# A change to a kernel

A Trainium2 kernel in raw Bass. Each change is traced through the code before it is run; then its result is given, and at the end why.

## The inputs

From the reference program:

~~~python
kernel_name = 'mk_seq_preln_d1_jaxref_r4_6a69b6'
~~~

The reference program's inputs, by name, type and shape:

~~~text
L0_attn_x: float32 [2, 1024, 512]
L0_attn_w_qkv: float32 [512, 1536]
L0_attn_w_out: float32 [512, 512]
L0_attn_decay_param: float32 [16]
L0_ffn_gate_w: float32 [512, 8]
L0_ffn_w_gate: float32 [8, 512, 352]
L0_ffn_w_up: float32 [8, 512, 352]
L0_ffn_w_down: float32 [8, 352, 512]
L0_ffn_sw_gate: float32 [512, 704]
L0_ffn_sw_up: float32 [512, 704]
L0_ffn_sw_down: float32 [704, 512]
~~~

## The kernel

This version passes the check below. Parts that the changes do not touch are left out, as marked.

~~~python
from contextlib import ExitStack
import concourse.bass as bass
from concourse import mybir
P = 128
F32 = mybir.dt.float32
F32R = mybir.dt.float32r
F16 = mybir.dt.float16
BF16 = mybir.dt.bfloat16
I32 = mybir.dt.int32
U32 = mybir.dt.uint32
ALU = mybir.AluOpType
ACT = mybir.ActivationFunctionType
# ... lines 13 to 18 left out
def preln_decay_attention_moe(nc, x, w_qkv, w_out, decay, gate_w, w_gate, w_up, w_down,
                              sw_gate, sw_up, sw_down, out):
    B, S, D = x.shape
    T = B * S
    HEADS = decay.shape[0]
    DH = D // HEADS
    E, _, F = w_gate.shape
    KC = D // P
    NT = T // P
    BLK = 512
    TPB = BLK // P
    NB = T // BLK
    BPS = S // BLK
    HALVES = sw_gate.shape[1] // F
    assert HALVES == 2 and NT % 4 == 0 and D == BLK
# ... lines 34 to 43 stand in the diff
    PAIRS = E // 2
    SIDE = JOBS // PAIRS
    PAIR_AT = 5
    assert JOBS == 36 and PAIRS == 4
    is_pair = lambda r: r % SIDE == PAIR_AT
    pair_of = lambda r: r // SIDE
    JW = JOBS
# ... lines 51 to 54 left out
    with ExitStack() as ctx:
        def sb(name, shape, dt=F32, stack=ctx):
            return stack.enter_context(nc.sbuf_tensor(name, shape, dt))
        def psum(name, shape, dt=F32, stack=ctx):
            return stack.enter_context(nc.psum_tensor(name, shape, dt))
        def sem(name):
            return ctx.enter_context(nc.semaphore(name))
        ident = sb("ident", [P, P])
        GU = KC * F
        DN = FC * D
# ... lines 65 to 68 left out
        squares = sb("squares", [P, DN], BF16, apart)
        apart.close()
        xg_even = sb("xg_even", [P, 2 * KC, P], F16)
# ... lines 72 to 74 left out
        SETS = E + 1
# ... lines 76 to 78 left out
        scale = sb("scale", [P, SETS, 3])
# ... lines 80 to 90 left out
        silu_scale = sb("silu_scale", [P, SETS])
        hid_scale = sb("hid_scale", [P, SETS])
        y_scale = sb("y_scale", [P, SETS])
        x_in = sb("x_in", [P, 2, D])
        xT = x_in[:, :, :].bitcast(F16).rearrange("p b (c q) -> p b c q", q=P)
# ... lines 96 to 127 left out
        whole = ExitStack()
# ... lines 129 to 138 left out
        attn.close()
        moe = ExitStack()
# ... lines 141 to 150 stand in the diff
        zeros = msb("zeros", [P, D // 8])
        iota_e = msb("iota_e", [P, E])
# ... lines 153 to 197 left out
        GROUP = 4
# ... lines 199 to 211 left out
        job_silu = msb("job_silu", [P, JW])
        job_hid = msb("job_hid", [P, JW])
# ... lines 214 to 217 left out
        RING = 5
        ring = [psum(f"ring{i}", [P, BLK], stack=pa) for i in range(RING)]
        ps_den = psum("ps_den", [P, BLK], stack=pa)
        ps_gate = psum("ps_gate", [P, 512], stack=pa)
# ... lines 222 to 233 stand in the diff
            phik_s kv_s sk_s skv_s carry_s phiq_s qk_s num_s den_mm den_max rden_s ex_mm a_s ah_s
            al_s out_mm xr0 xr1 x2_s stat2 var2 veps2 rstd2_s shift2_s norm2_s hi2_s xn2_s xg0 xg1 gw_sq_s gw_mm gw_set
# ... lines 236 to 242 stand in the diff
        chunks = range(KC)
        ps_rank, ps_acc = ps_rt[:, 0:2 * P], ps_rt[:, 2 * P:2 * P + 3 * JW]
        DOWN_DMAS = 4
        FIRST_TABLE = 5
        RANK_UNIT = 5
        LAST_TABLE = FIRST_TABLE + TOPK * NT // 4 - 1
        table_choices = lambda u: [m for m in (2 * (u - 2 * FIRST_TABLE), 2 * (u - 2 * FIRST_TABLE) + 1)
# ... lines 250 to 258 left out
        shared_done = [shared[:, at:at + raw.shape[1]].bitcast(F16) for at, raw in zip(shared_at, shared_raw)]
        assert shared_at[-1] + GAP == HALVES * EXPERT
        pieces = [(E, m // HALVES, m % HALVES, raw, done) for m, (raw, done) in enumerate(zip(shared_raw, shared_done))]
        SHARED_PIECES = len(pieces)
        pieces += [(e, kind, 0, routed_raw[:, e, at:at + n], routed_done[:, e, 2 * at:2 * (at + n)])
                   for e in range(E) for kind, (at, n) in enumerate(((GATE_AT, GU), (UP_AT, GU), (DOWN_AT, DN)))]
        NORM_UNIT = 3
# ... lines 266 to 269 left out
        norm_unit = lambda u: SHARED_PIECES + u - NORM_UNIT if NORM_UNIT <= u < NORM_UNIT + 3 * E else None
        def split_pieces(u):
            return [SHARED_PIECES + 3 * e + i for e in range(E) for i in range(3) if split_unit(e) + i == u]
        assert len(pieces) == PIECES
# ... lines 274 to 280 stand in the diff
            if m < FREE_PARTS:
                return num[:, m // KC, m % KC, :]
# ... lines 283 to 317 left out
        def bank(eng, freed_by, value):
            m = len(release)
            if m >= RING:
# ... lines 321 to 326 stand in the diff
            return [(w[:, 0:(FC - 1) * D].rearrange("p (c d) -> p c d", d=D),
# ... lines 328 to 339 left out
        def _(pe):
            def split_product(ps, pairs, ready=None):
                steps = []
# ... lines 343 to 349 left out
            def column_norms(m):
                w = pieces[m][3]
                pe.wait_ge(s["fold_s"], m + 1)
                if m:
                    pe.wait_ge(s["max_s"], m)
                if not by_columns(m):
                    pe.matmul(norms_of(m), ones_h[:, :], row_sum_h[:, m:m + 1], start=True, stop=True)\
                        .then_inc(s["norm_mm"], 1)
                    return
                n = w.shape[1] // 4
                for k in range(2):
                    ins = pe.matmul(norms_of(m), ones_h[:, :], squares[:, k * n:(k + 1) * n],
                                    start=(k == 0), stop=(k == 1))
                ins.then_inc(s["norm_mm"], 1)
# ... lines 364 to 459 left out
            def gate(t):
                if t == 0:
                    pe.wait_ge(s["gw_l_s"], 1)
                    pe.wait_ge(s["max_s"], SHARED_PIECES)
                pe.wait_ge(*tile_sem("xg", t))
                xg = xg_even if t % 2 == 0 else xg_odd
                at = 2 * E * t
                for k in chunks:
                    pe.matmul(ps_gate[:, at:at + 2 * E], xg[:, k, :], gw_hl[:, k, :], start=(k == 0), stop=False)
                for k in chunks:
                    ins = pe.matmul(ps_gate[:, at:at + E], xg[:, KC + k, :], gw_hl[:, k, 0:E], start=False,
                                    stop=(k == KC - 1))
                ins.then_inc(s["gate_mm"], 1)
            x_halves = lambda b: [xT[:, b, h * KC:(h + 1) * KC] for h in range(2)]
            def product(ps, a, w, n, start, stop, inside=None):
                steps = [(i, j, k) for k in range(n) for i, j in ((0, 0), (0, 1), (1, 0))]
                for q, (i, j, k) in enumerate(steps):
                    if q == 3 and inside is not None:
                        inside()
                    ins = pe.matmul(ps, a[i][:, k, :], w(j, k), start=(start and q == 0),
                                    stop=(stop and q == len(steps) - 1))
                return ins
            def pair_product(ps, a, ws, n, inside=None):
                steps = [(i, j, k) for k in range(n) for i, j in ((0, 0), (0, 1), (1, 0))]
                for q, (i, j, k) in enumerate(steps):
                    if q == 3 and inside is not None:
                        inside()
                    for h in range(2):
                        rows = slice(HALF * h, HALF * (h + 1))
                        ins = pe.matmul(ps[rows, :], a[i][:, k, rows], ws[h](j, k), start=(q == 0),
                                        stop=(q == len(steps) - 1), tile_position=(0, HALF * h))
                return ins
            def gate_pair(u, t, tb, ws, inside=None):
                pe.wait_ge(s[f"xin{tb}"], 8 * (t - tb) + 16)
                pe.wait_ge(s["silu_s"], u)
                pair_product(ps_g[:, 0:F], x_halves(tb), ws, KC, inside).then_inc(s["g_mm"], 1)
            def up_pair(u, tb, ws):
                pe.wait_ge(s["hid_s"], u)
                pair_product(ps_u[:, 0:F], x_halves(tb), ws, KC).then_inc(s["u_mm"], 1)
            def down_pair(u, t, ws):
# ... lines 500 to 550 stand in the diff
                        lambda j, c: part(DOWN_AT, j, c, DN, D))
            def routed_unit(r):
                return expert_parts(routed_done, pe.value_load(job_e[0:1, bass.ds(r, 1)], min_val=0, max_val=E - 1))
            def routed_pair(r):
                pe.wait_ge(s["copied"], 3 * (pair_of(r) + 1))
                return list(zip(routed_unit(r), expert_parts(copy_done, pair_of(r) % HALVES)))
            def rank_tokens():
                pe.wait_ge(s["picked_s"], 1)
                flat = picked[:, :, :].rearrange("p t e -> p (t e)")
                pe.matmul(ps_rank[:, 0:P], tri[:, :], flat, start=True, stop=True).then_inc(s["route_mm"], 1)
                pe.matmul(ps_rank[:, P:2 * P], ones[:, :], flat, start=True, stop=True).then_inc(s["route_mm"], 1)
            def table_product(m, start=False, stop=False):
                g, i = m // GROUP, m % GROUP
                pe.wait_ge(s["hot_s"], g + 1)
                pe.matmul(ps_acc[:, :], hot_p[:, g % 2, i, :], hot_j[:, g % 2, i].rearrange("p a j -> p (a j)"),
                          start=start, stop=stop).then_inc(s["route_mm"], 1)
# ... lines 567 to 625 left out
            last = (NB - 1) * TPB
# ... lines 627 to 684 stand in the diff
                    up_pair(u + 1, 1 - b, up_w)
                else:
                    gate_w, up_w = routed_unit(r + 1)[0:2]
                    gate_product(u + 1, t + 1, 1 - b, gate_w, inside=lambda: turn_hidden(u))
                    up_product(u + 1, 1 - b, up_w)
# ... lines 690 to 709 stand in the diff
            def load_x(t):
                if t >= TPB:
                    sp.wait_ge(s["xn1"], t - 3 if t < 2 * TPB + 2 else t - 1)
                sp.dma_start(x_rows(t), xf[t * P:(t + 1) * P, :]).then_inc(x_loaded(t)[0], 16)
            def load_res(t):
                if t >= 2:
                    sp.wait_ge(s["x2_s"], t - 1)
                else:
                    sp.wait_ge(s["xn1"], 2 * TPB)
                sp.dma_start(x_res[:, t % 2, :], xf[t * P:(t + 1) * P, :]).then_inc(s[f"xr{t % 2}"], 16)
            def store_tile(t):
# ... lines 721 to 723 left out
                sp.dma_start(out[t * P:(t + 1) * P, :], x2[:, t % 2, :]).then_inc(s[f"x2_out{t % 2}"], 16)
            def turn_rows(t):
                sp.wait_ge(s["xn2_s"], t + 1)
                if t == 0:
                    sp.wait_ge(s["norm_mm"], SHARED_PIECES)
                if t >= 2:
                    sp.wait_ge(s["gate_mm"], t - 1)
                sp.dma_start_transpose((xg_even if t % 2 == 0 else xg_odd)[:, :, :], xn2_hl[:, t % 2, :])\
                    .then_inc(s[f"xg{t % 2}"], 16)
                sp.dma_start(xn2_d[t * P:(t + 1) * P, :], xn2_hl[:, t % 2, :]).then_inc(s[f"xn2_out{t % 2}"], 16)
# ... lines 734 to 740 stand in the diff
            def turn_gathered(r):
# ... lines 742 to 750 stand in the diff
                    sp.wait_ge(s["w_lo"], m - 3 - EARLY_W if turn_of(m) < 6 else m - 2 - EARLY_W)
                rows = slice((m % KC) * P, (m % KC + 1) * P)
                src = w_qkv[rows, part_cols(m)] if m < QKV_PARTS else w_out[rows, :]
                sp.dma_start(raw(m), src).then_inc(raw_in(m)[0], 16)
# ... lines 755 to 758 left out
            sp.dma_start(gw[:, :, :], gate_w.rearrange("(k p) e -> p k e", p=P)).then_inc(s["gw_in"], 16)
# ... lines 760 to 763 left out
            def load_shared(at, src, done):
                sp.dma_start(shared[:, GAP + HALVES * at:GAP + HALVES * (at + GU)]
                             .rearrange("p (k f) -> p k f", f=HALVES * F),
# ... lines 767 to 777 stand in the diff
            load_part(QKV_PARTS + 1)
            load_shared(UP_AT, sw_up, "shared_u")
            load_part(QKV_PARTS + 2)
            sp.wait_ge(s["over_0"], 1)
            sp.wait_ge(s["w_lo"], QKV_PARTS - EARLY_W)
# ... lines 783 to 785 left out
            for n in range(NB + 2):
# ... lines 787 to 812 left out
                elif n:
                    for j in (0, 1):
# ... lines 815 to 823 stand in the diff
            sp.wait_ge(s["yo_half"], 16 * PAIRS)
            for q in range(2):
                sp.wait_ge(s[f"yo{q}"], 16 * ((NT + JOBS - 1 - q) // 2 + 1))
        @block.gpsimd
        def _(pool):
            step = [0]
            def const(ins):
                step[0] += 1
                ins.then_inc(s["cst_a"], 1)
# ... lines 833 to 911 left out
            pool.nop().then_inc(s["cst_b"], 1)
# ... lines 913 to 919 stand in the diff
                pool.wait_ge(s["xn2_out0"], 8 * NT)
                pool.wait_ge(s["xn2_out1"], 8 * NT)
                if r >= 2:
                    pool.wait_ge(s[f"xin{b}"], 8 * (NT + r - b))
# ... lines 924 to 965 left out
        def _(act):
# ... lines 967 to 985 left out
            def hi_a(n, c):
                i = n * KC + c
                act.wait_ge(s["a_s"], i + 1)
                if n:
                    act.wait_ge(s["out_mm"], n * TPB)
                act.copy(at_h[:, c, :], num[:, n % 2, c, :]).then_inc(s["ah_s"], 1)
# ... lines 992 to 1004 left out
            def rows_2(t):
# ... lines 1006 to 1015 left out
                act.copy(xn2_hl[:, t % 2, 0:D], xn2[:, :]).then_inc(s["hi2_s"], 1)
            def square(m):
                x, kind, h, w, done = pieces[m]
                if m < SHARED_PIECES:
                    act.wait_ge(*((s["shared_g"], 16), (s["shared_u"], 16), (s["shared_d"], 16 * DOWN_DMAS))[kind])
                if m == 0:
                    act.wait_ge(s["over_0"], 1)
                elif x < E and kind == 0:
                    act.wait_ge(s[f"w{x}"], 16 * 4)
                elif x <= 1 and kind == 2:
                    act.wait_ge(s["over_0"], 2 + x)
                if m:
                    act.wait_ge(s["norm_mm"], m)
# ... lines 1029 to 1033 left out
            def upper(m):
                x, kind, h, w, done = pieces[m]
# ... lines 1036 to 1052 left out
            act.activation(dec[:, :], dec[:, :], ACT.Exp, scale=-1.0).then_inc(s["dec_e"], 1)
            act.wait_ge(s["gw_in"], 16)
# ... lines 1055 to 1073 stand in the diff
                    hi_w(QKV_PARTS + i)
                if 0 <= i - NORM_STEP < SHARED_PIECES:
# ... lines 1076 to 1078 left out
            for n in blocks:
# ... lines 1080 to 1116 left out
                next_x(hi_x, 3)
                phi_parts(n, 3, 1)
# ... lines 1119 to 1151 stand in the diff
                        load_expert(act, e)
                for m in split_pieces(u):
                    upper(m)
                if norm_unit(u) is not None:
                    square(norm_unit(u))
# ... lines 1157 to 1169 stand in the diff
            job_step(JOBS - 2, 0, ahead=1)
            job_step(JOBS - 1, 1, ahead=0)
        @block.vector
        def _(dve):
            loc = [0]
            def link(ins):
                loc[0] += 1
                ins.then_inc(s["d_route"], 1)
# ... lines 1178 to 1250 left out
                dve.tensor_scalar(den[:, :], ps_den[:, :], DEN_EPS, None, ALU.max).then_inc(s["den_max"], 1)
# ... lines 1252 to 1285 left out
            def residual_stats(t):
                b = t % 2
                dve.wait_ge(s["x2_s"], t + 1)
# ... lines 1289 to 1293 left out
                residual_stats(t)
            def lo_2(t):
# ... lines 1296 to 1323 stand in the diff
                setn[0] += 1
                ins.then_inc(s["d_set"], 1)
                dve.wait_ge(s["d_set"], setn[0])
            def fold(m):
                half = pieces[m][3].shape[1] // 2
# ... lines 1329 to 1334 left out
            def column_max(m):
                x, kind, h, w, done = pieces[m]
# ... lines 1337 to 1357 left out
            def split(m):
                x, kind, h, w, done = pieces[m]
                n = w.shape[1]
                dve.wait_ge(s["upper_s"], m + 1)
                dve.scalar_tensor_tensor(out=done[:, n:2 * n], in0=w, scalar=scale[:, x, kind:kind + 1],
                                         in1=done[:, 0:n], op0=ALU.mult, op1=ALU.subtract).then_inc(s["split_s"], 1)
# ... lines 1364 to 1403 left out
            for n in blocks:
# ... lines 1405 to 1463 left out
                if n < NB - 1:
# ... lines 1465 to 1478 stand in the diff
            divide_chunk(NB - 1, 3)
# ... lines 1480 to 1482 left out
            lo_2(t + 2)
# ... lines 1484 to 1499 stand in the diff
                both = ps_gate[:, 0:NT * 2 * E].rearrange("p (t e) -> p t e", e=2 * E)
# ... lines 1501 to 1514 left out
            def best_two():
                for t in range(NT):
                    ins = dve.max(top[:, t, :], score[:, t, :])
# ... lines 1518 to 1631 left out
            def of_jobs(out_ap, values, done):
# ... lines 1633 to 1635 left out
                dve.tensor_reduce(out_ap[:, :], past[:, 0:JW], AX_X, ALU.add).then_inc(s["tables_s"], 1)
                dve.wait_ge(s["tables_s"], done)
            def job_weights():
# ... lines 1639 to 1648 stand in the diff
                       RANK_UNIT: first_slots, 6: slots, 7: places, 8: lambda: experts(job_ef, whole_no, jobs_end),
                       9: lambda: (experts(job_el, left_no, left_end), job_experts()), 11: job_waits,
                       2 * LAST_TABLE + 2: tables, 2 * LAST_TABLE + 3: job_masks,
                       HALVES * NT - 4: lambda: of_jobs(job_silu, silu_scale, 2),
# ... lines 1653 to 1663 stand in the diff
                    column_max(norm_unit(u - 1))
                for e in range(E):
# ... lines 1666 to 1668 left out
                    split(m)
                if norm_unit(u) is not None:
# ... lines 1671 to 1681 stand in the diff
                dve.tensor_copy(copy_done[:, d % HALVES, part], routed_done[:, e, part]).then_inc(s["copied"], 1)
# ... lines 1683 to 1689 stand in the diff
            job_step(JOBS - 2, 0, ahead=1)
            job_step(JOBS - 1, 1, ahead=0)
_INS = ['L0_attn_x', 'L0_attn_w_qkv', 'L0_attn_w_out', 'L0_attn_decay_param', 'L0_ffn_gate_w', 'L0_ffn_w_gate',
        'L0_ffn_w_up', 'L0_ffn_w_down', 'L0_ffn_sw_gate', 'L0_ffn_sw_up', 'L0_ffn_sw_down']
def kernel(**inputs):
# ... lines 1695 to 1704 left out
    B, S, D = inputs['L0_attn_x'].shape
# ... lines 1706 to 1709 left out
~~~

## The check

Each version is built for the chip and then run in the instruction-level simulator with its race detector on. The run must end, and the outputs must be finite and agree with the reference within bounds. A version can fail by a data race, a semaphore race, a deadlock, NaN or inf, wrong values, a read of memory that it has not written, or a refusal by the build. The simulator fills memory that was never written with NaN and refuses most reads of bytes that still belong to an earlier tile.

## Change 1, to the kernel above

~~~diff
--- before.py
+++ after.py
@@ -34,10 +34,13 @@
     FC = (F + P - 1) // P
     FCOL = [P * c for c in range(FC - 1)] + [F - P]
     OVER = P * FC - F
-    SHARED_F = (P * FC, HALVES * F - P * FC)
-    SHARED_AT = (0, P * FC)
-    TWIN = P // 2
-    assert SHARED_F[1] == P * (FC - 1) + TWIN
+    WHOLE = HALVES * F // P
+    REST = HALVES * F - P * WHOLE
+    assert REST == P // 2
+    STEPS = WHOLE + 1
+    SBLOCKS = NT // 2
+    SHARED_STEPS = STEPS * SBLOCKS
+    SBLK = 2 * P
     TOPK = 2
     HALF = P // 2
     JOBS = ((TOPK * T + E * (HALF - 1)) // HALF + 1) // 2
@@ -141,10 +144,18 @@
         msb = lambda name, shape, dt=F32: sb(name, shape, dt, moe)
         logits = msb("logits", [P, NT, E])
         x_job = msb("x_job", [P, 2, 2 * D], F16)
-        silu = msb("silu", [P, SHARED_F[0]])
-        hid = msb("hid", [P, SHARED_F[0]])
-        hidT = msb("hidT", [P, 2, FC, P], F16)
-        y_job = msb("y_job", [P, 2, D])
+        SHARED_SILU = SBLK
+        SHARED_HID = 2 * SBLK * WHOLE + 2 * P
+        work = msb("work", [P, D + SHARED_SILU + SHARED_HID // 2])
+        y_job = work[:, 0:2 * D].rearrange("p (b d) -> p b d", b=2)
+        silu = work[:, 2 * D:2 * D + F]
+        hid = work[:, 2 * D + F:2 * D + 2 * F]
+        hidT = work[:, 2 * D + 2 * F:2 * D + 2 * F + FC * P].bitcast(F16).rearrange("p (h c q) -> p h c q", h=2, c=FC)
+        assert 2 * D + 2 * F + FC * P <= D + SHARED_SILU + SHARED_HID // 2
+        silu_sh = work[:, D:D + SHARED_SILU]
+        hid_sh = work[:, D + SHARED_SILU:D + SHARED_SILU + SHARED_HID // 2].bitcast(F16)
+        hid_whole = hid_sh[:, 0:2 * SBLK * WHOLE].rearrange("p (c h q) -> p c h q", c=WHOLE, h=2)
+        hid_rest = hid_sh[:, 2 * SBLK * WHOLE:SHARED_HID].rearrange("p (h q) -> p h q", h=2)
         routed = msb("routed", [P, GAP + E * EXPERT])
         tri = msb("tri", [P, P])
         ones = msb("ones", [P, P])
@@ -222,12 +233,12 @@
         pa.close()
         pm = ExitStack()
         turn_h = psum("turn_h", [P, 4, P], stack=pm)
-        psum("ps_free", [P, 512], stack=pm)
+        ps_y2 = psum("ps_y2", [P, 512], stack=pm)
         ps_y = psum("ps_y", [P, D], stack=pm)
         ps_u = psum("ps_u", [P, 512], stack=pm)
         ps_rt = psum("ps_rt", [P, 512], stack=pm)
         ps_g = psum("ps_g", [P, 512], stack=pm)
-        ps_norm = psum("ps_norm", [P, 512], stack=pm)
+        ps_u2 = psum("ps_u2", [P, 512], stack=pm)
         pm.close()
         names = """wk0 wk1 wk2 wk3 wk4 wk5 wk6 wk7 w_in0 w_in1 w_in2 w_last w_hi w_lo w_lo_e ones_s consts dec_in dec_e dec_1 dec_ok gw_in
             xl0 xl1 xs0 xs1 stat1 var1 veps1 rstd1 shift1 xn1 turned1 hi1 lo1 k_mm v_mm q_mm k_act q_act
@@ -236,7 +247,7 @@
             gw_h_s gw_l_s gate_mm logit_s x2_out0 x2_out1 xn2_out0 xn2_out1 pad_out cst_a cst_b shared_g shared_u shared_d
             over_0 w0 w1 w2 w3 w4 w5 w6 w7 square_s fold_s norm_mm max_s set_s upper_s split_s
             d_set d_route rt_exp rt_exp_in picked_s hot_s route_mm tables_s xin0 xin1 gin0
-            gin1 yo_half copied g_mm u_mm silu_s hid_s turned_h hidTh_s hidT_s hidT_rest hid_twin y_mm y_s yo0 yo1""".split()
+            gin1 yo_half copied g_mm u_mm silu_s hid_s turned_h hidTh_s hidT_s y_mm y_s yo0 yo1""".split()
         s = {n: sem(n) for n in names}
         block = ctx.enter_context(nc.Block())
         blocks = range(NB)
@@ -274,7 +285,7 @@
         by_columns = lambda m: pieces[m][1] == 0
         def norms_of(m):
             n = pieces[m][3].shape[1] // 4 if by_columns(m) else 1
-            return ps_gate[:, P:P + n] if m < SHARED_PIECES else ps_norm[:, 0:n]
+            return ps_gate[:, P:P + n] if m < SHARED_PIECES else turn_h[:, :, :].rearrange("p c q -> p (c q)")[:, 0:n]
         FREE_PARTS = 2 * KC
         turn_of = lambda m: m - FREE_PARTS - (m >= QKV_PARTS)
         def raw(m):
@@ -321,6 +332,16 @@
                 eng.wait_ge(*release[m - RING])
             release.append((s[freed_by], value))
             return ring[m % RING]
+        def step_cols(h):
+            return SBLK if h % STEPS < WHOLE else P
+        def gate_bank(h):
+            return ps_g if h < STEPS or h % STEPS % 2 == 0 else ps_gate
+        def up_bank(h):
+            return ps_u if h % STEPS % 2 == 0 else ps_u2
+        def hidden_to(h, part):
+            n, c = divmod(h, STEPS)
+            return hid_whole[:, c, part, :] if c < WHOLE else hid_rest[:, part, :]
+        y_bank = lambda t: ps_y if t % 2 == 0 else ps_y2
         tile_sem = lambda pair, t: (s[f"{pair}{t % 2}"], 16 * (t // 2 + 1))
         def down_parts(w, src):
             full = (FC - 1) * P
@@ -500,51 +521,83 @@
                 pe.wait_ge(s["hidT_s"], u + 1)
                 pe.wait_ge(s["y_s"], t)
                 pair_product(ps_y[:, :], [hidT[:, h] for h in range(2)], ws, FC).then_inc(s["y_mm"], 1)
-            def gate_product(u, t, tb, w, first=False, inside=None, n=F):
+            def gate_product(u, t, tb, w, inside=None):
                 pe.wait_ge(s[f"xin{tb}"], 8 * (t - tb) + 16)
-                if not first:
-                    pe.wait_ge(s["silu_s"], u)
-                product(ps_g[:, 0:n], x_halves(tb), w, KC, True, True, inside).then_inc(s["g_mm"], 1)
-            def up_product(u, tb, w, first=False, n=F):
-                if not first:
-                    pe.wait_ge(s["hid_s"], u)
-                product(ps_u[:, 0:n], x_halves(tb), w, KC, True, True).then_inc(s["u_mm"], 1)
-            def turn_hidden(u, first=False, shared_half=None):
+                pe.wait_ge(s["silu_s"], u)
+                product(ps_g[:, 0:F], x_halves(tb), w, KC, True, True, inside).then_inc(s["g_mm"], 1)
+            def up_product(u, tb, w):
+                pe.wait_ge(s["hid_s"], u)
+                product(ps_u[:, 0:F], x_halves(tb), w, KC, True, True).then_inc(s["u_mm"], 1)
+            def turn_hidden(u):
                 pe.wait_ge(s["hid_s"], u + 1)
-                if shared_half == 1:
-                    pe.wait_ge(s["hid_twin"], u // 2 + 1)
-                if not first:
-                    pe.wait_ge(s["hidT_s"], u)
+                pe.wait_ge(s["hidT_s"], u)
                 for c, col in enumerate(FCOL):
-                    part = hid[:, col:col + P]
-                    if shared_half is not None:
-                        part = hid[:, c * P:(c + 1) * P]
-                    ins = pe.transpose(turn_h[:, c, :], part, ident[:, :])
+                    ins = pe.transpose(turn_h[:, c, :], hid[:, col:col + P], ident[:, :])
                 ins.then_inc(s["turned_h"], 1)
-            def down_product(u, t, w, start, stop, first=False, twin=False):
+            def down_product(u, t, w):
                 pe.wait_ge(s["hidT_s"], u + 1)
-                if start and not first:
-                    pe.wait_ge(s["y_s"], t)
-                if twin:
-                    pe.wait_ge(s["hidT_rest"], t + 1)
-                    product(ps_y[:, :], [hidT[:, h] for h in range(2)], w, FC - 1, start, False)
-                    for j in range(2):
-                        ins = pe.matmul(ps_y[:, :], hidT[:, 0, FC - 1, :], w(j, FC - 1), start=False, stop=(stop and j == 1))
-                    ins.then_inc(s["y_mm"], 1)
-                    return
-                ins = product(ps_y[:, :], [hidT[:, h] for h in range(2)], w, FC, start, stop)
-                if stop:
-                    ins.then_inc(s["y_mm"], 1)
+                pe.wait_ge(s["y_s"], t)
+                product(ps_y[:, :], [hidT[:, h] for h in range(2)], w, FC, True, True).then_inc(s["y_mm"], 1)
             halfword = lambda w, j, n, at, m: w[:, j * n + at:j * n + at + m]
-            def shared_gu(kind, half):
-                def chunk(j, k):
-                    at = (k % 2) * HALVES * F + SHARED_AT[half]
-                    return halfword(shared_done[HALVES * kind + k // 2], j, GU, at, SHARED_F[half])
-                return chunk
-            def shared_unit(half):
-                return shared_gu(0, half), shared_gu(1, half)
-            def shared_down(half):
-                return lambda j, c: halfword(shared_done[HALVES * 2 + half], j, DN, c * D, D)
+            PARTS_OF = ((0, 0), (0, 1), (1, 0))
+            def shared_product(ps, h, kind):
+                c = h % STEPS
+                steps = [(i, j, k) for k in chunks for i, j in PARTS_OF]
+                for q, (i, j, k) in enumerate(steps):
+                    w = halfword(shared_done[HALVES * kind + k // 2], j, GU, (k % 2) * HALVES * F + c * P,
+                                 P if c < WHOLE else REST)
+                    first, last = q == 0, q == len(steps) - 1
+                    if c < WHOLE:
+                        ins = pe.matmul(ps[:, 0:SBLK].rearrange("p (b q) -> p b q", b=2), w, xT[:, :, i * KC + k, :],
+                                        start=first, stop=last)
+                    else:
+                        for b in range(2):
+                            ins = pe.matmul(ps[REST * b:REST * (b + 1), 0:P], w, xT[:, b, i * KC + k, :],
+                                            start=first, stop=last, tile_position=(0, REST * b))
+                return ins
+            def shared_gate(h):
+                n, c = divmod(h, STEPS)
+                if c == 0:
+                    for b in range(2):
+                        pe.wait_ge(s[f"xin{b}"], 16 * (n + 1))
+                if 0 < h <= STEPS:
+                    pe.wait_ge(s["silu_s"], h)
+                elif h > STEPS:
+                    pe.wait_ge(s["silu_s"], h - 1)
+                if h == STEPS + 1:
+                    pe.wait_ge(s["rt_exp_in"], 1)
+                shared_product(gate_bank(h), h, 0).then_inc(s["g_mm"], 1)
+            def shared_up(h):
+                if h == 1:
+                    pe.wait_ge(s["den_max"], NB)
+                if h >= 2:
+                    pe.wait_ge(s["hidT_s"], h - 1)
+                shared_product(up_bank(h), h, 1).then_inc(s["u_mm"], 1)
+            def shared_down(n, between=None):
+                def w(j, c, rows=slice(0, P)):
+                    done = shared_done[HALVES * 2 + c // FC]
+                    return done[rows, j * DN + c % FC * D:j * DN + (c % FC + 1) * D]
+                for b in range(2):
+                    t = 2 * n + b
+                    if t >= 2:
+                        pe.wait_ge(s["y_s"], t - 1)
+                    else:
+                        pe.wait_ge(s["x2_s"], last + 2 * b + 2)
+                    for c in range(WHOLE):
+                        if b == 1 and c == FC and between is not None:
+                            between()
+                        pe.wait_ge(s["hidT_s"], STEPS * n + c + 1)
+                        for i, j in PARTS_OF:
+                            pe.matmul(y_bank(t)[:, :], hid_whole[:, c, i, b * P:(b + 1) * P], w(j, c),
+                                      start=(c == 0 and i == 0 and j == 0), stop=False)
+                pe.wait_ge(s["hidT_s"], STEPS * (n + 1))
+                for i, j in PARTS_OF:
+                    for b in range(2):
+                        rows = slice(REST * b, REST * (b + 1))
+                        ins = pe.matmul(y_bank(b)[:, :], hid_rest[rows, i, :], w(j, WHOLE, rows), start=False,
+                                        stop=(i == 1), tile_position=(REST * b, 0))
+                        if i == 1:
+                            ins.then_inc(s["y_mm"], 1)
             def expert_parts(done, e):
                 part = lambda at, j, k, n, m: done[:, e, 2 * at + j * n + k * m:2 * at + j * n + (k + 1) * m]
                 return (lambda j, k: part(GATE_AT, j, k, GU, F), lambda j, k: part(UP_AT, j, k, GU, F),
@@ -627,58 +680,61 @@
             sum_heads(NB - 1, KC - 1)
             pe.wait_ge(s["split_s"], SHARED_PIECES)
             pe.wait_ge(*release[ring_use(4)])
-            gate_w, up_w = shared_unit(0)
-            gate_product(0, 0, 0, gate_w, True, n=SHARED_F[0])
+            shared_gate(0)
             pe.wait_ge(*release[ring_use(2)])
-            up_product(0, 0, up_w, True, n=SHARED_F[0])
+            shared_up(0)
+            shared_gate(1)
             gate(before_last)
             expand(NB - 1)
-            gate_w, up_w = shared_unit(1)
-            gate_product(1, 0, 0, gate_w, n=SHARED_F[1])
-            up_product(1, 0, up_w, n=SHARED_F[1])
+            shared_up(1)
+            shared_gate(2)
             gate(before_last + 1)
             output(NB - 1, 0)
             output(NB - 1, 1)
-            pe.wait_ge(s["x2_s"], last + 1)
-            turn_hidden(0, True, shared_half=0)
             output(NB - 1, 2)
             gate(before_last + 2)
             output(NB - 1, 3)
             gate(before_last + 3)
-            pe.wait_ge(s["x2_s"], last + 2)
-            down_product(0, 0, shared_down(0), True, False, True)
-            for u in range(1, HALVES * NT):
-                t, half = u // 2, u % 2
-                t_next = (u + 1) // 2
-                n = F
-                if u + 1 < HALVES * NT:
-                    gate_w, up_w = shared_unit(1 - half)
-                    n = SHARED_F[1 - half]
-                else:
-                    pe.wait_ge(s["split_s"], len(pieces) - 1)
-                    pe.wait_ge(s["tables_s"], 1)
-                    gate_w, up_w = routed_unit(0)[0:2]
-                gate_product(u + 1, t_next, t_next % 2, gate_w, inside=lambda: turn_hidden(u, shared_half=half), n=n)
-                up_product(u + 1, t_next % 2, up_w, n=n)
-                if u == 1:
-                    gate(last)
-                if u == 2:
-                    gate(last + 2)
-                    gate(last + 3)
-                if norm_unit(u - 1) is not None:
-                    column_norms(norm_unit(u - 1))
-                if u == RANK_UNIT:
-                    rank_tokens()
-                for m in table_choices(u - 1):
-                    table_product(m, start=m == 0, stop=m == TOPK * NT - 1)
-                down_product(u, t, shared_down(half), half == 0, half == 1, t == 0, twin=half == 1)
-                if u == 1:
-                    gate(last + 1)
+            shared_up(2)
+            shared_gate(3)
+            shared_up(3)
+            for u in range(2, HALVES * NT):
+                n, p = u // 4, u % 4
+                def beside():
+                    if u == 3:
+                        gate(last + 2)
+                        gate(last + 3)
+                    if norm_unit(u - 1) is not None:
+                        column_norms(norm_unit(u - 1))
+                    if u == RANK_UNIT:
+                        rank_tokens()
+                    for m in table_choices(u - 1):
+                        table_product(m, start=m == 0, stop=m == TOPK * NT - 1)
+                if p == 3:
+                    shared_down(n, beside)
+                    continue
+                for h in (STEPS * n + 2 * p, STEPS * n + 2 * p + 1):
+                    shared_gate(h)
+                    shared_up(h)
+                    if u == 2:
+                        gate(last + h - 2 * p)
+                beside()
+            pe.wait_ge(s["split_s"], len(pieces) - 1)
+            pe.wait_ge(s["tables_s"], 1)
+            gate_w, up_w = routed_unit(0)[0:2]
+            gate_product(SHARED_STEPS, NT, 0, gate_w)
+            pe.wait_ge(s["hidT_s"], SHARED_STEPS)
+            up_product(SHARED_STEPS, 0, up_w)
             def job_step(r, b, ahead=2, pair=False, next_pair=False):
-                u = HALVES * NT + r
+                u = SHARED_STEPS + r
                 t = NT + r
                 if ahead == 0:
                     turn_hidden(u)
+                elif ahead == 3:
+                    gate_w, up_w = routed_unit(r + 1)[0:2]
+                    gate_product(u + 1, t + 1, 1 - b, gate_w)
+                    turn_hidden(u)
+                    up_product(u + 1, 1 - b, up_w)
                 elif next_pair:
                     gate_w, up_w = routed_pair(r + 1)[0:2]
                     gate_pair(u + 1, t + 1, 1 - b, gate_w, inside=lambda: turn_hidden(u))
@@ -690,20 +746,20 @@
                 if pair:
                     down_pair(u, t, routed_pair(r)[2])
                 else:
-                    down_product(u, t, routed_unit(r)[2], True, True)
+                    down_product(u, t, routed_unit(r)[2])
             pe.wait_ge(s["split_s"], len(pieces))
             r = 0
             while r < JOBS:
                 alike = 0
                 while r + alike < JOBS - 1 and not is_pair(r + alike) and not is_pair(r + alike + 1):
                     alike += 1
-                if r % 2 == 0 and alike >= 2:
+                if r > 0 and r % 2 == 0 and alike >= 2:
                     with pe.Fori(r // 2, (r + alike) // 2) as i:
                         job_step(2 * i, 0)
                         job_step(2 * i + 1, 1)
                     r = (r + alike) // 2 * 2
                 else:
-                    job_step(r, r % 2, 2 if r < JOBS - 1 else 0, is_pair(r), r + 1 < JOBS and is_pair(r + 1))
+                    job_step(r, r % 2, 3 if r == 0 else 2 if r < JOBS - 1 else 0, is_pair(r), r + 1 < JOBS and is_pair(r + 1))
                     r += 1
         @block.sync
         def _(sp):
@@ -734,7 +790,7 @@
             def turn_tile(t):
                 sp.wait_ge(*tile_sem("xn2_out", t))
                 if t >= 2:
-                    sp.wait_ge(s["u_mm"], HALVES * (t - 1))
+                    sp.wait_ge(s["u_mm"], STEPS * (t // 2))
                 else:
                     sp.wait_ge(s["xn1"], NT)
                 sp.dma_start_transpose(xT[:, t % 2], xn2_d[t * P:(t + 1) * P, :]).then_inc(s[f"xin{t % 2}"], 16)
@@ -742,9 +798,9 @@
                 b = r % 2
                 sp.wait_ge(s[f"gin{b}"], 8 * (r - b) + 16)
                 if r < 2:
-                    sp.wait_ge(s["u_mm"], HALVES * (NT - 1 + r))
+                    sp.wait_ge(s["u_mm"], SHARED_STEPS)
                 else:
-                    sp.wait_ge(s["u_mm"], HALVES * NT + r - 1)
+                    sp.wait_ge(s["u_mm"], SHARED_STEPS + r - 1)
                 sp.dma_start_transpose(xT[:, b], x_job[:, b, :]).then_inc(s[f"xin{b}"], 16)
             def load_part(m):
                 if m >= QKV_PARTS:
@@ -767,11 +823,11 @@
                              src.rearrange("(k p) f -> p k f", p=P)).then_inc(s[done], 16)
             def load_shared_down(h):
                 w = shared_raw[HALVES * 2 + h]
-                at, n = SHARED_AT[h], SHARED_F[h] // P
+                at, n = h * P * FC, (FC, WHOLE - FC)[h]
                 parts = [(w[:, 0:n * D].rearrange("p (c d) -> p c d", d=D),
                           sw_down[at:at + n * P, :].rearrange("(c p) d -> p c d", p=P))]
                 if h == 1:
-                    parts += [(w[TWIN * i:TWIN * (i + 1), n * D:DN], sw_down[at + n * P:HALVES * F, :]) for i in range(2)]
+                    parts += [(w[REST * i:REST * (i + 1), n * D:DN], sw_down[at + n * P:HALVES * F, :]) for i in range(2)]
                 for dst, src in parts:
                     sp.dma_start(dst, src).then_inc(s["shared_d"], 16)
             load_shared(GATE_AT, sw_gate, "shared_g")
@@ -815,9 +871,7 @@
                         if n < NB:
                             store_tile((n - 1) * TPB + j)
                             turn_rows((n - 1) * TPB + j)
-                if n == NB:
-                    turn_tile(2)
-            for t in range(3, NT):
+            for t in range(2, NT):
                 turn_tile(t)
             for r in range(JOBS):
                 turn_gathered(r)
@@ -913,7 +967,7 @@
             pool.memset(routed_raw[0:OVER, 2:E, DOWN_AT + (FC - 1) * D:EXPERT], 0.0).then_inc(s["over_0"], 1)
             def add_shared(t):
                 pool.wait_ge(s["y_s"], t + 1)
-                pool.dma_start(out[t * P:(t + 1) * P, :], y_job[:, t % 2, :], accum_op=ALU.add)\
+                pool.dma_start(out[t * P:(t + 1) * P, :], y_job[:, 0, :], accum_op=ALU.add)\
                     .then_inc(s[f"yo{t % 2}"], 16)
             def gather(r):
                 b = r % 2
@@ -1055,19 +1109,28 @@
             def hi_gate():
                 act.wait_ge(s["gw_set"], 5)
                 act.activation(gw_hl[:, :, 0:E], gw[:, :, :], ACT.Copy, scale=gw_scale[:, 0:1]).then_inc(s["gw_h_s"], 1)
-            def gate_silu(u, by, first=False, n=F):
+            def shared_silu(h):
+                act.wait_ge(s["g_mm"], h + 1)
+                if h:
+                    act.wait_ge(s["hid_s"], h)
+                n = step_cols(h)
+                act.activation(silu_sh[:, 0:n], gate_bank(h)[:, 0:n], ACT.Silu, scale=silu_scale[:, E:E + 1])\
+                    .then_inc(s["silu_s"], 1)
+            def shared_upper(h):
+                act.wait_ge(s["hid_s"], h + 1)
+                act.copy(hidden_to(h, 0), up_bank(h)[:, 0:step_cols(h)]).then_inc(s["hidTh_s"], 1)
+            def gate_silu(u, by):
                 act.wait_ge(s["g_mm"], u + 1)
-                if not first:
-                    act.wait_ge(s["hid_s"], u)
-                act.activation(silu[:, 0:n], ps_g[:, 0:n], ACT.Silu, scale=by).then_inc(s["silu_s"], 1)
-            def upper_hidT(u, first=False):
-                act.wait_ge(s["turned_h"], u + 1)
+                act.wait_ge(s["hid_s"], u)
+                act.activation(silu[:, :], ps_g[:, 0:F], ACT.Silu, scale=by).then_inc(s["silu_s"], 1)
+            def upper_hidT(r):
+                act.wait_ge(s["turned_h"], r + 1)
                 act.copy(hidT[:, 0], turn_h[:, 0:FC, :]).then_inc(s["hidTh_s"], 1)
-            def move_y(t, b, first=False):
+            def move_y(t):
                 act.wait_ge(s["y_mm"], t + 1)
-                if not first:
-                    act.wait_ge(s[f"yo{b}"], 8 * (t - b))
-                act.activation(y_job[:, b, :], ps_y[:, :], ACT.Copy, scale=y_scale[:, E:E + 1])\
+                if t:
+                    act.wait_ge(*tile_sem("yo", t - 1))
+                act.activation(y_job[:, 0, :], y_bank(t)[:, :], ACT.Copy, scale=y_scale[:, E:E + 1])\
                     .then_inc(s["y_s"], 1)
             def piece_step(i):
                 if i < KC:
@@ -1119,33 +1182,30 @@
                 carry_states(n, 3)
                 piece_step(n * KC + 3)
                 rows_before(1, 1)
-            shared_by = silu_scale[:, E:E + 1]
             before_last = (NB - 2) * TPB
             last = (NB - 1) * TPB
-            gate_silu(0, shared_by, True, n=SHARED_F[0])
-            hi_a(NB - 1, 0)
-            hi_a(NB - 1, 1)
-            gate_silu(1, shared_by, n=SHARED_F[1])
-            hi_a(NB - 1, 2)
-            hi_a(NB - 1, 3)
+            shared_silu(0)
+            shared_silu(1)
+            for c in chunks:
+                hi_a(NB - 1, c)
             rows_2(before_last + 2)
             rows_2(before_last + 3)
-            upper_hidT(0)
+            shared_upper(0)
             rows_2(last)
+            shared_silu(2)
+            shared_upper(1)
             rows_2(last + 1)
             rows_2(last + 2)
-            gate_silu(2, shared_by, n=SHARED_F[0])
-            upper_hidT(1)
+            shared_upper(2)
+            shared_silu(3)
             rows_2(last + 3)
-            move_y(0, 0, first=True)
+            shared_upper(3)
             for u in range(2, HALVES * NT):
-                t, half = u // 2, u % 2
-                upper_hidT(u)
-                if u + 1 < HALVES * NT:
-                    gate_silu(u + 1, shared_by, n=SHARED_F[1 - half])
-                else:
-                    act.wait_ge(s["tables_s"], 2)
-                    gate_silu(u + 1, job_silu[:, 0:1])
+                n, p = u // 4, u % 4
+                if p < 3:
+                    for h in (STEPS * n + 2 * p, STEPS * n + 2 * p + 1):
+                        shared_silu(h)
+                        shared_upper(h)
                 for e in range(2, E):
                     if u == 3 * e - 1:
                         act.wait_ge(s["over_0"], 4)
@@ -1157,13 +1217,17 @@
                 if u == 3:
                     act.wait_ge(s["rt_exp_in"], 1)
                     act.activation(tab_a[:, :, :], tab_a[:, :, :], ACT.Exp).then_inc(s["rt_exp"], 1)
-                if half == 1:
-                    move_y(t, t % 2, first=t < 2)
+                if p == 3:
+                    move_y(2 * n)
+                if p == 0:
+                    move_y(2 * n - 1)
+            act.wait_ge(s["tables_s"], 2)
+            gate_silu(SHARED_STEPS, job_silu[:, 0:1])
+            move_y(NT - 1)
             def job_step(r, b, ahead=2):
-                u = HALVES * NT + r
-                upper_hidT(u)
+                upper_hidT(r)
                 if ahead >= 1:
-                    gate_silu(u + 1, job_silu[:, bass.ds(r + 1, 1)])
+                    gate_silu(SHARED_STEPS + r + 1, job_silu[:, bass.ds(r + 1, 1)])
             with act.Fori(0, JOBS // 2 - 1) as i:
                 job_step(2 * i, 0)
                 job_step(2 * i + 1, 1)
@@ -1296,28 +1360,26 @@
                 dve.wait_ge(s["hi2_s"], t + 1)
                 hl = xn2_hl[:, t % 2, :]
                 dve.tensor_tensor(hl[:, D:2 * D], xn2[:, :], hl[:, 0:D], ALU.subtract).then_inc(s["xn2_s"], 1)
-            def rest_hidT(u, twin=False):
+            def shared_hidden(h):
+                dve.wait_ge(s["silu_s"], h + 1)
+                dve.wait_ge(s["u_mm"], h + 1)
+                n = step_cols(h)
+                up = up_bank(h)[:, 0:n]
+                dve.scalar_tensor_tensor(out=up, in0=up, scalar=hid_scale[:, E:E + 1], in1=silu_sh[:, 0:n],
+                                         op0=ALU.mult, op1=ALU.mult).then_inc(s["hid_s"], 1)
+            def shared_rest(h):
+                dve.wait_ge(s["hidTh_s"], h + 1)
+                dve.tensor_tensor(hidden_to(h, 1), up_bank(h)[:, 0:step_cols(h)], hidden_to(h, 0), ALU.subtract)\
+                    .then_inc(s["hidT_s"], 1)
+            def rest_hidT(u):
                 dve.wait_ge(s["hidTh_s"], u + 1)
-                if twin:
-                    whole, last = slice(0, FC - 1), hidT[TWIN:P, 0, FC - 1]
-                    dve.tensor_tensor(hidT[:, 1, whole], turn_h[:, whole, :], hidT[:, 0, whole], ALU.subtract)\
-                        .then_inc(s["hidT_rest"], 1)
-                    dve.tensor_tensor(last, turn_h[TWIN:P, FC - 1, :], last, ALU.subtract).then_inc(s["hidT_s"], 1)
-                    return
                 dve.tensor_tensor(hidT[:, 1], turn_h[:, 0:FC, :], hidT[:, 0], ALU.subtract).then_inc(s["hidT_s"], 1)
-            def hidden(u, by, first=False, n=F):
+            def hidden(u, r, by):
                 dve.wait_ge(s["silu_s"], u + 1)
                 dve.wait_ge(s["u_mm"], u + 1)
-                if not first:
-                    dve.wait_ge(s["turned_h"], u)
-                if n == SHARED_F[1]:
-                    at = n - TWIN
-                    twice = lambda ap: ap.unsqueeze(1).broadcast_to([P, 2, TWIN])
-                    dve.scalar_tensor_tensor(out=hid[:, at:at + 2 * TWIN].rearrange("p (i n) -> p i n", i=2),
-                                             in0=twice(ps_u[:, at:n]), scalar=by, in1=twice(silu[:, at:n]),
-                                             op0=ALU.mult, op1=ALU.mult).then_inc(s["hid_twin"], 1)
-                    n = at
-                dve.scalar_tensor_tensor(out=hid[:, 0:n], in0=ps_u[:, 0:n], scalar=by, in1=silu[:, 0:n],
+                if r is not None:
+                    dve.wait_ge(s["turned_h"], r)
+                dve.scalar_tensor_tensor(out=hid[:, :], in0=ps_u[:, 0:F], scalar=by, in1=silu[:, :],
                                          op0=ALU.mult, op1=ALU.mult).then_inc(s["hid_s"], 1)
             setn = [0]
             def set_link(ins):
@@ -1465,14 +1527,13 @@
                     tile_before(residual, 2)
                 tile_before(lo_2, 1)
             t = (NB - 2) * TPB
-            shared_by = hid_scale[:, E:E + 1]
             denominators(NB - 1)
             residual_sum(t + 2)
             residual_sum(t + 3)
+            shared_hidden(0)
             divide_chunk(NB - 1, 0)
             residual_stats(t + 2)
             divide_chunk(NB - 1, 1)
-            hidden(0, shared_by, True, n=SHARED_F[0])
             lo_a_chunk(NB - 1, 0)
             divide_chunk(NB - 1, 2)
             lo_a_chunk(NB - 1, 1)
@@ -1484,16 +1545,19 @@
             residual(t + 4)
             lo_2(t + 3)
             residual(t + 5)
-            hidden(1, shared_by, n=SHARED_F[1])
-            rest_hidT(0)
+            shared_hidden(1)
+            shared_rest(0)
             lo_2(t + 4)
             residual(t + 6)
+            shared_rest(1)
             lo_2(t + 5)
             residual(t + 7)
+            shared_hidden(2)
             lo_2(t + 6)
-            rest_hidT(1, twin=True)
+            shared_rest(2)
             lo_2(t + 7)
-            hidden(2, shared_by, n=SHARED_F[0])
+            shared_hidden(3)
+            shared_rest(3)
             wide = lambda ap: ap.unsqueeze(2).broadcast_to([P, NT, E])
             def softmax_in():
                 dve.wait_ge(s["gate_mm"], NT)
@@ -1639,10 +1703,12 @@
                 of_jobs(job_y, y_scale, 4)
                 dve.tensor_tensor(job_y[:, :], job_y[:, :], job_w[:, :], ALU.mult).then_inc(s["tables_s"], 1)
                 dve.wait_ge(s["tables_s"], 5)
-            def weigh_y(r, b):
+            def weigh_y(r, b, first=False):
                 t = NT + r
                 dve.wait_ge(s["y_mm"], t + 1)
                 dve.wait_ge(s[f"yo{b}"], 8 * (t - b))
+                if first:
+                    dve.wait_ge(*tile_sem("yo", NT - 1))
                 dve.tensor_scalar(y_job[:, b, :], ps_y[:, :], job_y[:, bass.ds(r, 1)], None, ALU.mult)\
                     .then_inc(s["y_s"], 1)
             routing = {2: softmax_in, 3: lambda: (softmax_out(), best_two()), 4: lambda: (best_experts(), picks()),
@@ -1653,11 +1719,11 @@
                        HALVES * NT - 3: lambda: of_jobs(job_hid, hid_scale, 3),
                        HALVES * NT - 2: job_weights}
             for u in range(2, HALVES * NT):
-                rest_hidT(u, twin=u % 2 == 1)
-                if u + 1 < HALVES * NT:
-                    hidden(u + 1, shared_by, n=SHARED_F[1 - u % 2])
-                else:
-                    hidden(u + 1, job_hid[:, 0:1])
+                n, p = u // 4, u % 4
+                if p < 3:
+                    for h in (STEPS * n + 2 * p, STEPS * n + 2 * p + 1):
+                        shared_hidden(h)
+                        shared_rest(h)
                 if 2 * FIRST_TABLE <= u <= 2 * LAST_TABLE and u % 2 == 0:
                     one_hots(u // 2 - FIRST_TABLE)
                 if norm_unit(u - 1) is not None:
@@ -1671,11 +1737,12 @@
                     fold(norm_unit(u))
                 if u in routing:
                     routing[u]()
+            hidden(SHARED_STEPS, None, job_hid[:, 0:1])
             def job_step(r, b, ahead=2):
-                rest_hidT(HALVES * NT + r)
+                rest_hidT(SHARED_STEPS + r)
                 if ahead >= 1:
-                    hidden(HALVES * NT + r + 1, job_hid[:, bass.ds(r + 1, 1)])
-                weigh_y(r, b)
+                    hidden(SHARED_STEPS + r + 1, r + 1, job_hid[:, bass.ds(r + 1, 1)])
+                weigh_y(r, b, ahead == 3)
             def copy_expert(d, i):
                 e = dve.value_load(job_e[0:1, JW + d:JW + d + 1], min_val=0, max_val=E - 1)
                 part = slice(*(2 * GATE_AT, 2 * UP_AT, 2 * DOWN_AT, 2 * EXPERT)[i:i + 2])
@@ -1683,7 +1750,7 @@
             dve.wait_ge(s["split_s"], len(pieces))
             for side in range(PAIRS):
                 for b in range(3):
-                    job_step(SIDE * side + b, (SIDE * side + b) % 2)
+                    job_step(SIDE * side + b, (SIDE * side + b) % 2, 3 if side == b == 0 else 2)
                     copy_expert(side, b)
                 for r in range(SIDE * side + 3, min(SIDE * (side + 1), JOBS - 2)):
                     job_step(r, r % 2)
~~~

### Trace

1. Hunks in order.
   - Constants: `WHOLE`, `REST`, `STEPS`, `SBLK` replace `SHARED_F`, `TWIN`.
   - SBUF: `work` replaces `silu`, `hid`, `hidT`, `y_job`, with overlapping shared views.
   - PSUM: `ps_free` becomes `ps_y2`, `ps_norm` becomes `ps_u2`; routed norms move to `turn_h`.
   - Semaphores: `hidT_rest`, `hid_twin` go.
   - PE: `shared_gate/up/down` over pairs of tiles; first job peeled (`ahead=3`).
   - SP: `turn_tile` and `turn_gathered` thresholds; `turn_tile(2)` moved.
   - Pool: `add_shared` reads `y_job[:, 0]`.
   - ACT and DVE: `shared_silu/upper/hidden/rest`, `move_y` single-buffered, job indices.

2. Numbers. JOBS=36, E=8 and D=512 fit T=2048, NT=16, NB=4. The loops `2 * p, 2 * p + 1` with p<3 fit STEPS=6: WHOLE=5, FC=3, F=352 (2F=704=5·128+64). SHARED_STEPS=48. `work` is 512+256+1408=2176 fp32; the old four were 384+384+384+1024=2176. No growth. The job views end at 1024+704+384=2112, inside 2176.

3. Operands. A whole step uses `w` [128,128], moving `xT[:, :, i*KC+k, :]` [128,2,128] and 256 output columns, inside a bank. The rest step writes partitions 0-63 and 64-127 as column tiles, each with its own start; zero regions are per bank and quadrant, so they are independent. In `shared_down` the rest uses row tiles at 0 and 64. Do two row tiles meet in one bank? `y_bank(b)` sends them to `ps_y` and `ps_y2`, so no. The down chunk c=5 is piece 1, chunk 2, filled twice by `w[REST * i:REST * (i + 1), n * D:DN]` with n=2. Four DMAs still match `DOWN_DMAS`. DVE's in-place multiply takes one PSUM tensor, one SBUF tensor and a pointer scalar: legal.

4. Gate banks. h=0..5 all use `ps_g`, waiting `silu_s` h; h=6 waits 6. From h=7 banks alternate: h=8 waits `silu_s` 7, which covers silu(6), the last reader of `ps_g`. h=12 is `ps_g`, h=11 `ps_gate`; alternation survives the block edge. First use of `ps_gate` at h=7 waits `rt_exp_in`; the lines that raise it are left out.

5. Up banks. h uses `ps_u` or `ps_u2`; `pe.wait_ge(s["hidT_s"], h - 1)` covers rest(h-2). The chain hid_s, hidTh_s, hidT_s orders DVE, ACT, DVE on that bank. `shared_up(1)` waits `den_max` NB. Seven pa banks are printed, and the wait ring_use(4) for `ps_g` and ring_use(2) for `ps_u` fits one unseen bank first, which puts `ps_den` under `ps_u2`. Closed by that wait.

6. Shared hidden overwritten? `shared_upper(6)` needs hid_s 7, hence u_mm 7, and PE issues up(6) after `shared_down(0)`. The Trainium skill's tensor engine page states matmuls start and complete in program order. Closed. `silu_sh` is rewritten only after `hid_s` h.

7. y path. `shared_down(n)` waits y_s t-1 before reusing a bank: t=2 needs y_s 1 (move_y(0), ACT u=3), t=3 needs 2 (move_y(1), ACT u=4). y_mm rises by one per b, in order. `move_y(t)` waits `tile_sem("yo", t - 1)`, so the single `y_job[:, 0]` is drained first. `weigh_y(0)` waits yo0 128 and, by `first`, yo1 128. Without the latter tile 15's DMA would still be reading; it is present because side 0, b 0 passes 3.

8. Preamble as a deadlock hunt. PE: gate0, up0, gate1 (silu_s 1), expand, up1, gate2 (silu_s 2), outputs, up2 (hidT_s 1), gate3, up3. ACT: silu0, silu1 (hid_s 1; DVE does hidden(0) before any divide), hi_a, rows 10 and 11, upper0, rows 12, silu2, upper1, rows 13 and 14, upper2, silu3, rows 15, upper3. DVE: hidden1, rest0, lo 12, residual 14, rest1, lo 13, residual 15, hidden2, lo 14, rest2, lo 15, hidden3. rest1 needs upper1, which follows silu2; g_mm 3 comes from gate2 before the outputs. rows 15 follows silu3, which needs gate3, after up2, which needs rest0. turn_rows(13) needs gate_mm 12, reached by `gate(before_last + 3)`. No cycle.

9. First tiles. `shared_gate(0)` waits xin0 and xin1 at 16. Where tile 1 is turned is left out; its wait is `xn1` NT, and only `turn_tile(2)` was moved. Tile 2 now waits u_mm 6, reached at PE u=2, and is needed at h=6, u=4. Turning it after `turn_rows(15)` needs gate_mm 14, also reached at u=2. Closed for the printed part.

10. Middle trip u=7: PE in `shared_down(1)` needs y_s 1 and 2, already given, then `beside` does column_norms(norm_unit(6)). ACT's square(norm_unit(7)) waits for that norm. DVE's column_max waits it too, after hidden and rest of 6..11 are done. Table products: DVE one_hots at u=10, PE at u=11 inside `shared_down(2)`; no reverse wait printed. Softmax: DVE u=2 waits gate_mm 16, delivered by `beside` at u=3, which needs hidT_s up to 6, raised before softmax_in.

11. Norms on `turn_h`: first at u=4, when PE has passed x2_s last+4; last at u=27. turn_hidden(48) waits hid_s 49, after DVE's column_max. Closed.

12. Handover. gate_product(48) waits xin0 8·16+16=144 = 128+16, and silu_s 48. `silu` (words 1024-1376) lies over `hid_whole`: gate_silu(48) waits g_mm 49, after the last down. `hid` and `hidT` follow it. up_product waits hidT_s 48. `turned_h` starts at zero: upper_hidT(0) waits 1, hidden(49) waits 1, rest_hidT(48) waits hidTh_s 49. move_y(15) comes after gate_silu(48), as it formerly came after gate_silu(32), so the Pool order with gather(0) sees the same dependency. y_s then passes to DVE only after 16.

13. Job loop. r=0 and 1 single, r=2 has alike=2, giving Fori(1,2), then r=4. turn_gathered(r) for r≥2 waits 48+r-1, the up of r-2. Counts agree. x2 banks: `ps_y` waits x2_s last+2 as formerly; `ps_y2` waits last+4, after all outputs' readers.

14. Aliasing of `work` with the closed attention stack. `silu_sh` sits at words 512-768, where DVE's `hid` formerly came later, and `hid_whole` chunks 2 and 3 land at 1280-1792, formerly written by `move_y` only after every output. They are now written after rows 14 and 15 on ACT. Which attention buffer lies there is left out, so a race there remains possible but unshown.

15. Weighing. Counts, banks, shapes and handovers close. The riskiest printed access is the first `weigh_y` into `y_job[:, 0]`, closed by `dve.wait_ge(*tile_sem("yo", NT - 1))`. The residue is step 14, a race, and step 9, a hang, both on unseen lines. The forecast is a pass.

Verdict before the run: it passes the check (chance of passing: 70 in 100).

### Result

The version failed with a data race.

~~~text
RaceCondition: Single-core race (core 0)
WRITE(squares) without proper synchronization with prior op WRITE(xg_even) that updates xg0 to 128, but this WRITE only waited on xg0 >= 112. The prior op is SDMA packets on HWDGE queue of SP (qSPDynamicHW) engines 0,1,2,3,4,5,6,7,8,9,10,11,12,13,14,15 (#100 on engine 0).
Prior Instruction I-8503 :  SP DmaTransposeAnt wait:S[gate_mm]>=13 out=[dt.float16@xg_even_set:[[1024, 128], [128, 8], [1, 128]]] in=[dt.float16@xn2_hl_set:[[2048, 128], [1, 1024]]] tile_src_rows=16 tile_src_cols=128  update:S[xg0]+=16
Current Instruction I-10142 : ACT Activation wait:S[norm_mm]>=6 out=[dt.bfloat16@squares_set:[[1536, 128], [1, 1408]]] in=[dt.float32@routed_set+1536:[[36352, 128], [1, 1408]], 0, 1, 0] func=ActivationFunctionType.Square  update:S[square_s]++1
~~~

## Trying a fix

The two writes share bytes: `squares` was freed by `apart.close()` before `xg_even` was allocated. The prior op waits gate_mm 13, so it is `turn_rows(14)`, which brings xg0 to 128. The current op waits norm_mm 6, so it is `square(6)`, first run at ACT u=3. Its inherited xg0 112 is only tile 12. Formerly `gate(last + 2)` and `gate(last + 3)` ran at PE u=2, and ACT's `upper_hidT(3)` waited for the later `turn_hidden(3)`. The change moves both gates into `beside` at u=3, whereas ACT there needs only shared steps through 5. ACT's `rt_exp_in` wait follows the square. The repair can order the first routed square after both last gates: `squares` is longer than `xg_even`, so `xg_odd` may overlap too. Waiting for all NT gates covers their reads and DMAs.

~~~diff
--- before.py
+++ after.py
@@ -1079,4 +1079,6 @@
                 elif x <= 1 and kind == 2:
                     act.wait_ge(s["over_0"], 2 + x)
+                if m == SHARED_PIECES:
+                    act.wait_ge(s["gate_mm"], NT)
                 if m:
                     act.wait_ge(s["norm_mm"], m)
~~~

gate_mm 16 follows xg0 128 and xg1 128 and both final reads. The new wait closes no cycle: at u=3 PE needs hidT_s only through 6, which ACT supplied at u=2, and x2_s 16; `shared_down(0)` needs no y_s, and its `beside` has no norm before the gates. Later squares follow in ACT order. No space is added. A second fault behind this one, in the `work` views or left-out routing lines, is the remaining risk. Chance of passing: 82 in 100.

The patched version passed the check.

The run confirms that the added wait orders the first routed square after the last transposes and gate reads; it was not run on a chip. This cures the fault; `square(6)` can no longer overlap gates 14 and 15. That `xg_odd` overlaps too was guessed at left-out lines; no run tested it. "which ACT supplied at u=2" is false: DVE's `shared_rest` raises `hidT_s`.

## Why change 1 failed

The deciding rule is from the Trainium skill's overview: engines are ordered only by semaphores. Here `norm_mm` 6 orders `square(6)` after the norm of the piece before it and says nothing of gates 14 and 15. What protected these lines before was `turned_h`, raised by transposes that PE issued after both gates.

On hardware the result could be wrong: squares may overwrite rows before `gate(14)` reads them, or the transpose may overwrite squares.

The trace in hindsight. No step visited the write to `squares`. Step 10 came nearest: "ACT's square(norm_unit(7)) waits for that norm" treated the norm as the only constraint, and the same step placed gates 14 and 15 in `beside` at u=3 without setting them against ACT's `square(6)` in that trip.

The lines `squares = sb("squares", [P, DN], BF16, apart)`, `apart.close()`, `xg_even = sb(...)` show the reuse, and `turn_rows(0)`, waiting `norm_mm` for `SHARED_PIECES`, guards its other direction.

Step 10 also says `beside` at u=3 needs `hidT_s` up to 6; before `between()` runs, 5 suffices.

Step 15 was wrong to say that "handovers close" and that what remained was "both on unseen lines": the handover of the shared bytes from `xg_even` to `squares` was open, and its waits are on printed lines.

Steps 9 and 14 left a hang and a race in `work` open. The patched version keeps those lines and passed, so the check shows neither.

To carry over. When a change moves a reader later on one engine or drops another engine's per-trip wait, list the buffers that share freed space (here `squares` and `xg_even`) and rederive, by count, what still orders the new owner's first write after the old owner's last write and read.
